# A change to a kernel

A Trainium2 kernel in raw Bass. Each change is traced through the code before it is run; then its result is given, and at the end why.

## The inputs

From the reference program:

~~~python
kernel_name = 'mk_vit_tower_postln_d1_tok_img1024_r4_8a078d'
~~~

The reference program's inputs, by name, type and shape:

~~~text
x: float32 [16, 3, 96, 96]
L0_tok_W: float32 [768, 256]
L0_attn_ln1_g: float32 [256]
L0_attn_ln1_b: float32 [256]
L0_attn_Wqkv: float32 [256, 768]
L0_attn_bqkv: float32 [768]
L0_attn_Wo: float32 [256, 256]
L0_attn_bo: float32 [256]
L0_attn_ln2_g: float32 [256]
L0_attn_ln2_b: float32 [256]
L0_attn_W1: float32 [256, 1024]
L0_attn_b1: float32 [1024]
L0_attn_W2: float32 [1024, 256]
L0_attn_b2: float32 [256]
L0_ffn_W1: float32 [8, 256, 1024]
L0_ffn_b1: float32 [8, 1024]
L0_ffn_W2: float32 [8, 1024, 256]
L0_ffn_b2: float32 [8, 256]
L0_ffn_Wr: float32 [256, 8]
L0_ffn_br: float32 [8]
~~~

## The kernel

This version passes the check below. Parts that the changes do not touch are left out, as marked.

~~~python
from contextlib import ExitStack
import numpy as np
import concourse.bass as bass
from concourse.bass import ds
from concourse import mybir
ALU = mybir.AluOpType
ACT = mybir.ActivationFunctionType
F32 = mybir.dt.float32
BF16 = mybir.dt.bfloat16
I32 = mybir.dt.int32
AX = mybir.AxisListType.X
P = 128
IMGS, SEQ, D, H, HD = 16, 36, 256, 16, 16
TOK = IMGS * SEQ
KT = D // P
TILES = [(t, min(P, TOK - t)) for t in range(0, TOK, P)]
NT = len(TILES)
PATCH_K = 3 * 16 * 16 // P
F = 1024
FT = F // P
E = 8
PAIRS = IMGS // 2
EARLY_IMGS = 2 * P // SEQ // 2 * 2
HG = 3
GROUPS = [(o, min(HG, H - o)) for o in range(0, H, HG)]
VW = HD + 1
HB = 3 * HG
OT_AT = 2 * HB * VW
HO = 2 * HB
CH = P
NCH = (TOK - E) // CH + E
EXP_W = KT * F + FT * D
ROW_W = D + 2
EPS = 1e-5
NEG = -1e30
def const_layout():
    at, out = 0, {}
    for name, w in (("ident", P), ("headmask", 4), ("cos", NT * HD), ("sin", NT * HD), ("before", P), ("ones", P),
                    ("vmask", H * VW), ("causal", 8 * SEQ), ("id64", 64), ("tokno", NT), ("thr", E * NT),
                    ("earlier", E * E), ("chunkno", (NCH + 1) * E), ("slotno", CH), ("eidx", E)):
        out[name] = (at, at + w)
        at += w
    return out, at
def shape_constants():
# ... lines 45 to 47 left out
    def put(name, a):
        lo, hi = lay[name]
        c[:, lo:hi] = np.broadcast_to(a, (P,) + a.shape[1:]).reshape(P, hi - lo)
    put("ident", np.eye(P))
    put("headmask", ((p[:, None] % 64) // HD == np.arange(4)[None, :]).astype(np.float32))
    inv = 1.0 / 10000.0 ** (np.arange(0, HD, 2, dtype=np.float32) / np.float32(HD))
    pos = ((p[:, None] + P * np.arange(NT)[None, :]) % SEQ).astype(np.float32)
    ang = pos[:, :, None] * np.concatenate([inv, inv]).astype(np.float32)[None, None, :]
    sign = np.where(np.arange(HD) < HD // 2, -1.0, 1.0)
    put("cos", np.cos(ang))
    put("sin", np.sin(ang) * sign)
    put("before", (p[:, None] < p[None, :]).astype(np.float32))
    put("ones", np.ones((P, P)))
    vm = (p[:, None] // SEQ == np.arange(H)[None, :] % HG).astype(np.float32)
    put("vmask", np.repeat(vm, VW, axis=1))
    q = p % 64
    ca = np.where((q[:, None] < SEQ) & (np.arange(SEQ)[None, :] > q[:, None]), NEG, 0.0)
    put("causal", np.tile(ca, (1, 8)))
    put("id64", (q[:, None] == np.arange(64)[None, :]).astype(np.float32))
    put("tokno", p[:, None] + P * np.arange(NT)[None, :] + 1.0)
    put("thr", np.tile(CH * np.arange(NT), E)[None, :])
    put("earlier", (np.arange(E)[None, :] < np.arange(E)[:, None]).astype(np.float32).reshape(1, -1))
    put("chunkno", np.repeat(np.arange(NCH + 1), E)[None, :])
    put("slotno", np.arange(CH)[None, :])
    put("eidx", np.arange(E)[None, :])
    return c
def tower(nc, xT_d, tokw_d, wqkv_d, wo_d, w1_d, w2_d, we_d, wr_d, b1_d, rows_d, cols_d, eb_d, const_d, out_d):
    ctx = ExitStack()
    with ctx:
        def sb(name, shape, dt=F32):
            return ctx.enter_context(nc.sbuf_tensor(name, shape, dt))
        def sem(name):
            return ctx.enter_context(nc.semaphore(name))
        lay, cw = const_layout()
        const = sb("const", [P, cw])
        def cst(name):
            return const[:, lay[name][0]:lay[name][1]]
        ident = cst("ident")
        xs_dram = nc.dram_tensor("chunk_rows", [(NCH + 1) * CH, ROW_W], F32, kind="Internal").ap()
        eb_dram = nc.dram_tensor("expert_bias_parts", [3, E * D], BF16, kind="Internal").ap()
        v_dram = nc.dram_tensor("v_scratch", [TOK, D], F32, kind="Internal").ap()
        RES = 2
        we = sb("expert_w", [P, E * EXP_W])
        early = we[:, RES * EXP_W:E * EXP_W]
        at = [0]
        def carve(n):
            at[0] += n
            assert at[0] <= (E - RES) * EXP_W
            return early[:, at[0] - n:at[0]]
        dif = carve(2 * H * SEQ).rearrange("p (b n) -> p b n", b=2)
        prob = carve(2 * H * SEQ).rearrange("p (b n) -> p b n", b=2)
        vb = carve(IMGS * HO * VW).rearrange("p (i o c) -> p i o c", i=IMGS, o=HO)
        vrep = carve(IMGS * D).rearrange("p (i c) -> p i c", i=IMGS)
        tokw = carve(PATCH_K * D).rearrange("p (k n) -> p k n", k=PATCH_K)
        wqkv = carve(KT * 3 * D).rearrange("p (k n) -> p k n", k=KT)
        assert at[0] <= 4 * EXP_W
        at[0] = 4 * EXP_W
        km_f = carve(KT * 4 * TOK)
        km = km_f.rearrange("p (t h n) -> p t h n", t=KT, h=4)
        xT = km_f[:, 0:PATCH_K * TOK].rearrange("p (k n) -> p k n", k=PATCH_K)
        wo = sb("wo", [P, KT, D])
        w1 = carve(KT * F).rearrange("p (k n) -> p k n", k=KT)
        w2 = sb("w2", [P, FT, D])
        wr = sb("wr", [P, KT, E])
        b1 = sb("b1", [P, E * FT])
        b1s = sb("b1s", [P, FT])
        rows = sb("rows", [P, 5 * D + E])
        cols = sb("cols", [P, 4 * KT + FT])
        res = sb("res", [P, NT, D])
        mid = sb("mid", [P, NT, D])
        pay = sb("pay", [P, NT, ROW_W])
        x2 = carve(NT * D).rearrange("p (i c) -> p i c", i=NT)
        nT = sb("nT", [P, KT, TOK])
        oT = nT
        bst = sb("bst", [P, NT, 6])
        mv = sb("mv", [P, NT, 2])
        nw = sb("nw", [P, 4, NT])
        scr = sb("scr", [P, 6336 + 2 * HO * HD])
        nrm = [x2, scr[:, 0:NT * D].rearrange("p (i c) -> p i c", i=NT), pay]
        qk = scr[:, 0:1024].rearrange("p (b n) -> p b n", b=2)
        ropec = scr[:, 1024:2048].rearrange("p (b n) -> p b n", b=2)
        ropes = scr[:, 2048:3072].rearrange("p (b n) -> p b n", b=2)
        vt = mid
        QTW = TOK + 32
        qT = scr[:, 3584:3584 + KT * QTW].rearrange("p (t n) -> p t n", t=KT)
        pT = scr[:, 4800:4800 + 1536].rearrange("p (b g n) -> p b g n", b=2, g=len(GROUPS))
        on = scr[:, 6336:6336 + 2 * HO * HD].rearrange("p (b n) -> p b n", b=2)
        xe = scr[:, 0:ROW_W]
        xeT = scr[:, ROW_W:ROW_W + D].rearrange("p (k n) -> p k n", k=KT)
        hidT = scr[:, 2304:2304 + FT * TOK].rearrange("p (k n) -> p k n", k=FT)
        gh = scr[:, 3072:3072 + F].rearrange("p (k n) -> p k n", k=FT)
        eh = scr[:, 3072 + F:3072 + 2 * F].rearrange("p (k n) -> p k n", k=FT)
        w1s = w2
        perm = nT[:, :, :].rearrange("p k n -> p (k n)")[:, 0:NT * CH].rearrange("p (i n) -> p i n", i=NT)
        ez = [res[:, b, :] for b in (0, 2)]
        eout = [res[:, b, :] for b in (1, 3)]
        xk = mid[:, :, :].rearrange("p i c -> p (i c)")
        ebr = scr[0:3, NT * D:NT * D + E * D // 2].bitcast(BF16)
        zero = pay[:, 0, :]
        est = sb("est", [P, 2, 16])
        eti = sb("eti", [P, 2], I32)
        EBP = E * D // P
        ebf = sb("ebf", [P, 3, EBP])
        ebp = sb("ebp", [P, 3, EBP], BF16)
        lg = sb("lg", [P, NT, E])
        lmax = sb("lmax", [P, NT])
        first = sb("first", [P, NT, E])
        gate = sb("gate", [P, NT])
        onehot = sb("onehot", [P, NT, E])
        onehotb = sb("onehotb", [P, NT, E], BF16)
        beforeb = sb("beforeb", [P, P], BF16)
        onesb = sb("onesb", [P, P], BF16)
        cnt = sb("cnt", [P, 4, E])
        tmp = sb("tmp", [P, (NCH + 1) * E])
        table = sb("table", [P, 1])
        meta = sb("meta", [P, NCH + 1])
        metai = sb("metai", [P, NCH + 2], I32)
        row = sb("row", [P, NT])
        rowi = sb("rowi", [P, NT], I32)
        mx = sb("mx", [P, 2, H])
        rinv = sb("rinv", [P, 2, HO])
        caus = sb("caus", [P, 8 * SEQ], BF16)
        id64 = sb("id64b", [P, 64], BF16)
        score = [ctx.enter_context(nc.psum_tensor(f"bank{b}{b + 1}", [P, 1024], F32)) for b in (0, 2)]
        bank = [score[b // 2][:, (b % 2) * 512:(b % 2 + 1) * 512] for b in range(4)]
        bank45 = ctx.enter_context(nc.psum_tensor("bank45", [P, 1024], F32))
        bank += [bank45[:, 0:512], bank45[:, 512:1024]]
        bank67 = ctx.enter_context(nc.psum_tensor("bank67", [P, 1024], F32))
        bank += [bank67[:, 0:512], bank67[:, 512:1024]]
        xt_in = [sem(f"xt_in{k}") for k in range(PATCH_K)]
        const_in = sem("const_in")
        rows_in = sem("rows_in")
        wqkv_in = sem("wqkv_in")
        mlp_in = sem("mlp_in")
        vt_out = [sem(f"vt_out{i}") for i in range(NT)]
        vrep_in = [sem(f"vrep_in{s}") for s in range(2)]
        out_st = sem("out_st")
        tok_mm = sem("tok_mm")
        res_ready = sem("res_ready")
        dve = sem("dve")
        pl = sem("pl")
        nrm_ready = [sem(f"nrm_ready{l}") for l in range(3)]
        nT_mm = [sem(f"nT_mm{l}") for l in range(3)]
        nT_ready = [sem(f"nT_ready{l}") for l in range(3)]
        qk_mm = sem("qk_mm")
        v_mm = sem("v_mm")
        qk_ready = sem("qk_ready")
        ropec_ready = sem("ropec_ready")
        ropes_ready = sem("ropes_ready")
        rope_ready = sem("rope_ready")
        vt_ready = sem("vt_ready")
        qkT_mm = sem("qkT_mm")
        qT_ready = sem("qT_ready")
        km_ready = sem("km_ready")
        qpad_ready = sem("qpad_ready")
        mask_ready = sem("mask_ready")
        vb_ready = sem("vb_ready")
        score_mm = sem("score_mm")
        dif_ready = sem("dif_ready")
        prob_ready = sem("prob_ready")
        pT_mm = sem("pT_mm")
        pT_ready = sem("pT_ready")
        av_mm = sem("av_mm")
        on_ready = sem("on_ready")
        oT_mm = sem("oT_mm")
        oT_ready = sem("oT_ready")
        mid_ready = sem("mid_ready")
        wo_mm = sem("wo_mm")
        x2_ready = sem("x2_ready")
        hx_ready = sem("hx_ready")
        up_mm = sem("up_mm")
        hid_ready = sem("hid_ready")
        down_mm = sem("down_mm")
        x3_ready = sem("x3_ready")
        we_in = [sem(f"we_in{e}") for e in range(E)]
        b1_in = sem("b1_in")
        eb_in = sem("eb_in")
        eb_split = sem("eb_split")
# ... lines 226 to 252 left out
        y_room = sem("y_room")
        eout_ready = sem("eout_ready")
        store_begun = sem("store_begun")
        eout_room = sem("eout_room")
        estep = [sem(f"estep{j}") for j in range(14)]
        block = ctx.enter_context(nc.Block())
        def inverse_root(eng, link, vh, y, a, b, var, fused=True):
            link(eng.tensor_scalar(vh, var, EPS, -0.5, ALU.add, ALU.mult))
            link(eng.tensor_scalar(y.bitcast(I32), vh.bitcast(I32), -0.5, float(0x5F3759DF - 0x40400000),
                                   ALU.mult, ALU.add))
            for _ in range(3):
                if fused and y.shape[1] == 1:
                    link(eng.scalar_tensor_tensor(out=b, in0=y, scalar=y, in1=vh, op0=ALU.mult, op1=ALU.mult))
                else:
                    link(eng.tensor_tensor(a, y, y, ALU.mult))
                    link(eng.tensor_tensor(b, a, vh, ALU.mult))
                if fused:
                    link(eng.scalar_tensor_tensor(out=y, in0=b, scalar=1.5, in1=y, op0=ALU.add, op1=ALU.mult))
                else:
                    link(eng.tensor_scalar(b, b, 1.5, None, ALU.add))
                    link(eng.tensor_tensor(y, b, y, ALU.mult))
        def chunks_in_use(eng):
            eng.wait_ge(meta_ready, 2)
            return eng.value_load(metai[0:1, NCH + 1:NCH + 2], min_val=1, max_val=NCH)
        @block.sync
        def _(sp):
            for k in range(PATCH_K):
                sp.dma_start(xT[:, k, :], xT_d[:, k, :]).then_inc(xt_in[k], 16)
                sp.dma_start(tokw[:, k, :], tokw_d[:, k, :]).then_inc(xt_in[k], 16)
            sp.dma_start(const[:, :], const_d).then_inc(const_in, 16)
            sp.dma_start(cols[:, :], cols_d).then_inc(const_in, 16)
            sp.dma_start(rows[:, :], rows_d.broadcast_to((P, 5 * D + E))).then_inc(rows_in, 16)
            sp.dma_start(wqkv[:, :, :], wqkv_d).then_inc(wqkv_in, 16)
            sp.dma_start(wo[:, :, :], wo_d).then_inc(mlp_in, 16)
            sp.dma_start(w1[:, :, :], w1_d).then_inc(mlp_in, 16)
            sp.dma_start(w2[:, :, :], w2_d).then_inc(mlp_in, 16)
            sp.dma_start(wr[:, :, :], wr_d).then_inc(mlp_in, 16)
            sp.dma_start(b1[:, :], b1_d).then_inc(b1_in, 16)
            sp.dma_start(ebf[:, 0, :], eb_d).then_inc(eb_in, 16)
            sp.wait_ge(zero_ready, 1)
            sp.dma_start(xs_dram.rearrange("(c p) d -> p c d", p=CH),
                         zero.rearrange("p (o d) -> p o d", o=1).broadcast_to((P, NCH + 1, ROW_W)))\
                .then_inc(rows_cleared, 16)
            for i, (t0, n) in enumerate(TILES):
                sp.wait_ge(vt_ready, i + 1)
                sp.dma_start(v_dram[t0:t0 + n, :], vt[0:n, i, :]).then_inc(vt_out[i], 16)
                if i in (2, NT - 1):
                    part = 0 if i == 2 else 1
                    lo, hi = (0, EARLY_IMGS) if part == 0 else (EARLY_IMGS, IMGS)
                    for t in range(2) if part == 0 else range(2, NT):
                        sp.wait_ge(vt_out[t], 16)
                    for j in range(HG):
                        sp.dma_start(vrep[SEQ * j:SEQ * (j + 1), lo:hi, :],
                                     v_dram.rearrange("(i k) c -> k i c", k=SEQ)[:, lo:hi, :])\
                            .then_inc(vrep_in[part], 16)
            for e in range(RES):
                sp.dma_start(we[:, e * EXP_W:(e + 1) * EXP_W], we_d[e]).then_inc(we_in[e], 16)
            sp.wait_ge(eb_split, 3)
            sp.dma_start(eb_dram.rearrange("s (p c) -> p s c", p=P), ebp[:, :, :]).then_inc(ebp_out, 16)
            sp.wait_ge(av_mm, PAIRS)
            sp.wait_ge(ebp_out, 16)
            for e in range(RES, E - 1):
                sp.dma_start(we[:, e * EXP_W:(e + 1) * EXP_W], we_d[e]).then_inc(we_in[e], 16)
            sp.wait_ge(oT_ready, PAIRS)
            sp.dma_start(ebr, eb_dram).then_inc(ebr_in, 16)
            sp.wait_ge(up_mm, 2 * FT)
            sp.wait_ge(hx_ready, NT)
            for e in range(E - 1, E):
                sp.dma_start(we[:, e * EXP_W:(e + 1) * EXP_W], we_d[e]).then_inc(we_in[e], 16)
            n_chunks = chunks_in_use(sp)
            sp.wait_ge(xs_out, 16 * NT)
            sp.dma_start(xk[:, ROW_W:2 * ROW_W], xs_dram[0:CH, :]).then_inc(x0_in, 16)
            sp.dma_start(xe, xs_dram[CH:2 * CH, :]).then_inc(xe_in, 16)
            with sp.Fori(2, NCH + 1) as c:
                with sp.If(c < n_chunks + 1):
                    sp.wait_ge(xeT_mm, c)
                    sp.wait_ge(xk_ready, c)
                    sp.dma_start(xe, xs_dram[ds(c * CH, CH), :]).then_inc(xe_in, 16)
        @block.tensor
        def _(pe):
            def transpose_tile(l, i):
                t0, n = TILES[i]
                b = bank[(1 if l == 2 else 5) + i % 2]
                pe.wait_ge(nrm_ready[l], i + 1)
                if i >= 2:
                    pe.wait_ge(nT_ready[l], i - 1)
                for k in range(KT):
                    last = pe.transpose(b[:, k * P:k * P + n], nrm[l][0:n, i, k * P:(k + 1) * P], ident[0:n, 0:n])
                last.then_inc(nT_mm[l], 1)
            def embed(i, k):
                t0, n = TILES[i]
                last = pe.matmul(bank[i][0:n, 0:D], xT[:, k, t0:t0 + n], tokw[:, k, :],
                                 start=(k == 0), stop=(k == PATCH_K - 1))
                if k == PATCH_K - 1:
                    last.then_inc(tok_mm, 1)
# ... lines 348 to 373 left out
            def project_v(i):
                t0, n = TILES[i]
                dst = bank[6 if i == NT - 1 else 2 * (i % 2) + 1]
                for k in range(KT):
                    last = pe.matmul(dst[0:n, 0:D], nT[:, k, t0:t0 + n], wqkv[:, k, 2 * D:3 * D],
                                     start=(k == 0), stop=(k == KT - 1))
                last.then_inc(v_mm, 1)
            def turn_qk(i):
                t0, n = TILES[i]
                pe.wait_ge(rope_ready, i + 1)
                if i == 0:
                    pe.wait_ge(res_ready, NT)
                else:
                    pe.wait_ge(qT_ready, i)
                    pe.wait_ge(km_ready, i)
                for j, dst in enumerate((bank[4][:, 0:P], bank[4][:, P:2 * P], bank[7][:, 0:P], bank[4][:, 2 * P:3 * P])):
                    last = pe.transpose(dst[:, 0:n], ropec[0:n, i % 2, j * P:(j + 1) * P], ident[0:n, 0:n])
                last.then_inc(qkT_mm, 1)
# ... lines 392 to 427 left out
            def turn_probs(p):
                pe.wait_ge(prob_ready, p + 1)
                if p >= 1:
                    pe.wait_ge(pT_ready, p)
                else:
                    pe.wait_ge(nT_ready[0], NT)
                    pe.wait_ge(qT_ready, NT)
                    pe.wait_ge(km_ready, NT)
                for g, (o, nh) in enumerate(GROUPS):
                    last = pe.transpose(bank45[0:nh * SEQ, g * P:(g + 1) * P],
                                        prob[:, p % 2, o * SEQ:(o + nh) * SEQ], ident)
                last.then_inc(pT_mm, 1)
# ... lines 440 to 453 left out
            def turn_out(p):
                pe.wait_ge(on_ready, p + 1)
                if p == PAIRS - 1:
                    pe.wait_ge(oT_ready, p)
                for k in range(KT):
                    last = pe.transpose(bank[6 + k][:, OT_AT:OT_AT + P], on[:, p % 2, k * P:(k + 1) * P], ident)
                last.then_inc(oT_mm, 1)
            def out_proj(i):
                t0, n = TILES[i]
                if i == 0:
                    pe.wait_ge(mlp_in, 64)
                    pe.wait_ge(dif_ready, PAIRS)
                if i == 3:
                    pe.wait_ge(pT_ready, PAIRS)
                pe.wait_ge(oT_ready, -(-(t0 + n) // (2 * SEQ)))
                for k in range(KT):
                    last = pe.matmul(bank[i][0:n, 0:D], oT[:, k, t0:t0 + n], wo[:, k, :],
                                     start=(k == 0), stop=(k == KT - 1))
                last.then_inc(wo_mm, 1)
# ... lines 473 to 500 left out
            HT = TOK // 2
# ... lines 502 to 527 left out
            def logits(i):
                t0, n = TILES[i]
                if i == 0:
                    pe.wait_ge(rows_in, 16)
                pe.matmul(bank[3][0:n, i * E:(i + 1) * E], cst("ones")[0:1, 0:n], rows[0:1, 5 * D:],
                          start=True, stop=False)
                pe.wait_ge(nT_ready[2], i + 1)
                for k in range(KT):
                    last = pe.matmul(bank[3][0:n, i * E:(i + 1) * E], nT[:, k, t0:t0 + n], wr[:, k, :],
                                     start=False, stop=(k == KT - 1))
                return last
# ... lines 539 to 551 left out
            def turn_rows(c):
                pe.wait_ge(xe_in, 16 * c)
                for k in range(KT):
                    last = pe.transpose(bank[5][:, k * P:(k + 1) * P], xe[:, k * P:(k + 1) * P], ident)
                last.then_inc(xeT_mm, 1)
            def expert_up(c, first=False):
                pe.wait_ge(xeT_ready, c + 1)
                for s in range(2):
                    pe.wait_ge(w1s_ready[s], c + 1)
                    if not first:
                        pe.wait_ge(gh_ready[s], c)
                    for j in range(4):
                        for k in range(KT):
                            at = (2 * s + k) * 512 + j * P
                            last = pe.matmul(bank[s][:, j * P:(j + 1) * P], w1s[:, at // D, at % D:at % D + P],
                                             xeT[:, k, :], start=(k == 0), stop=(k == KT - 1))
                    last.then_inc(eup_mm[s], 1)
            def expert_down(done, e, dst=bank[6], last_chunk=False):
                hidden, ready = (gh, gh_ready) if last_chunk else (eh, eh_ready)
                pe.wait_ge(ready[0], done)
                if not last_chunk:
                    pe.wait_ge(y_room, done)
                pe.matmul(dst[:, 0:D], onesb[0:3, :], ebr[:, ds(e * D, D)], start=True, stop=False)
                for j in range(FT):
                    if j == 4:
                        pe.wait_ge(ready[1], done)
                    last = pe.matmul(dst[:, 0:D], hidden[:, j, :], we[:, ds(e * EXP_W + KT * F + j * D, D)],
                                     start=False, stop=(j == FT - 1))
                last.then_inc(ey_mm, 1)
# ... lines 581 to 586 left out
            last.then_inc(xeT_mm, 1)
            n_chunks = chunks_in_use(pe)
            def expert_of(c):
                return pe.value_load(metai[0:1, ds(c, 1)], min_val=0, max_val=E - 1)
            pe.wait_ge(ebr_in, 16)
            for e in range(E):
# ... lines 593 to 597 left out
            expert_down(1, expert_of(0))
            with pe.Fori(2, NCH) as c:
                with pe.If(c < n_chunks):
                    expert_up(c)
                    turn_rows(c + 1)
                    expert_down(c, expert_of(c - 1))
            expert_down(n_chunks, expert_of(n_chunks - 1), bank[7], last_chunk=True)
        @block.vector
        def _(v):
            count = [0]
            def link(ins):
                count[0] += 1
                ins.then_inc(dve, 1)
                v.wait_ge(dve, count[0])
            seen = [0]
            def stats(src, i):
                n = TILES[i][1]
                seen[0] += 1
                link(v.bn_stats(bst[0:n, i, :], src[0:n, i, :]))
                v.bn_aggr(mv[0:n, i, :], bst[0:n, i, :]).then_inc(stat_ready, 1)
            def normalise(l, src, lo, hi, by_pool=0):
                if by_pool:
                    v.wait_ge(root_ready, by_pool)
                else:
                    v.wait_ge(stat_ready, seen[0])
                    vh, y, a, b = (nw[:, j, lo:hi] for j in range(4))
                    inverse_root(v, link, vh, y, a, b, mv[:, lo:hi, 1])
                for i in range(lo, hi):
                    n = TILES[i][1]
                    v.tensor_scalar(nrm[l][0:n, i, 0:D], src[0:n, i, :], mv[0:n, i, 0:1], nw[0:n, 1, i:i + 1],
                                    ALU.subtract, ALU.mult).then_inc(nrm_ready[l], 1)
            def empty_qk(i):
                n = TILES[i][1]
                v.wait_ge(qk_mm, i + 1)
                if i == 0:
                    v.wait_ge(rows_in, 16)
                if i >= 2:
                    v.wait_ge(ropec_ready, i - 1)
                v.tensor_tensor(qk[0:n, i % 2, :], bank[2 * (i % 2)][0:n, :], rows[0:n, 0:2 * D],
                                ALU.add).then_inc(qk_ready, 1)
            def empty_v(i):
                n = TILES[i][1]
                src = bank[6 if i == NT - 1 else 2 * (i % 2) + 1]
                v.wait_ge(v_mm, i + 1)
                v.tensor_tensor(vt[0:n, i, :], src[0:n, 0:D], rows[0:n, 2 * D:3 * D],
                                ALU.add).then_inc(vt_ready, 1)
            def rotate(i):
                n = TILES[i][1]
                v.wait_ge(qk_ready, i + 1)
                if i >= 2:
                    v.wait_ge(rope_ready, i - 1)
                q4 = qk[0:n, i % 2, :].rearrange("p (h a c) -> p h a c", a=2, c=HD // 2)
                s4 = ropes[0:n, i % 2, :].rearrange("p (h a c) -> p h a c", a=2, c=HD // 2)
                sn = cst("sin")[0:n, i * HD:(i + 1) * HD].rearrange("p (o a c) -> p o a c", o=1, a=2)
                for a in range(2):
                    last = v.tensor_tensor(s4[:, :, a, :], q4[:, :, 1 - a, :],
                                           sn[:, :, a, :].broadcast_to((n, 2 * H, HD // 2)), ALU.mult)
                last.then_inc(ropes_ready, 1)
            def mask_keys(i):
                t0, n = TILES[i]
                v.wait_ge(qkT_mm, i + 1)
                src = bank[7][:, 0:n].rearrange("p (o n) -> p o n", o=1).broadcast_to((P, 4, n))
                hm = cst("headmask").rearrange("p (h o) -> p h o", o=1).broadcast_to((P, 4, n))
                v.tensor_tensor(km[:, 0, :, t0:t0 + n], src, hm, ALU.mult).then_inc(km_ready, 1)
            link(v.memset(mv[:, :, :], 1.0))
            link(v.memset(onehotb[:, :, :], 0.0))
            for lo, hi in ((0, 1), (1, 3), (3, NT)):
                for i in range(lo, hi):
                    v.wait_ge(res_ready, i + 1)
                    stats(res, i)
                if lo < 3:
                    normalise(0, res, lo, hi)
            v.wait_ge(const_in, 32)
            for i in range(NT):
                empty_qk(i)
                if i == 0:
                    rotate(i)
                    normalise(0, res, 3, NT, by_pool=1)
                if i < NT - 1:
                    empty_v(i)
# ... lines 678 to 683 left out
            def soft_in(p):
                v.wait_ge(score_mm, p + 1)
                if p >= 2:
                    v.wait_ge(prob_ready, p - 1)
                s4 = score[p % 2][:, :].rearrange("p (b n) -> p b n", b=2)[:, :, 0:8 * SEQ]\
                    .rearrange("p b (h k) -> p b h k", k=SEQ)
                link(v.tensor_reduce(mx[:, p % 2, :].rearrange("p (b h) -> p b h", b=2), s4, AX, ALU.max))
                v.tensor_tensor(dif[:, p % 2, :].rearrange("p (b h k) -> p b h k", b=2, k=SEQ), s4,
                                mx[:, p % 2, :].rearrange("p (b h o) -> p b h o", b=2, o=1)
                                .broadcast_to((P, 2, 8, SEQ)), ALU.subtract).then_inc(dif_ready, 1)
            def soft_out(p):
                v.wait_ge(av_mm, p + 1)
# ... lines 696 to 703 left out
                for im in range(2):
                    r = slice(64 * im, 64 * im + 64)
                    last = v.tensor_tensor(
                        on[r, p % 2, :].rearrange("p (b o c) -> p b o c", b=2, c=HD), o4[r, :, im, :, 0:HD],
                        rinv[r, p % 2, :].rearrange("p (b h o) -> p b h o", b=2, o=1)
                        .broadcast_to((64, 2, HB, HD)), ALU.mult)
                last.then_inc(on_ready, 1)
            def add_x2(i):
                n = TILES[i][1]
                v.wait_ge(wo_mm, i + 1)
                v.wait_ge(mid_ready, i + 1)
                v.tensor_tensor(x2[0:n, i, :], bank[i][0:n, 0:D], mid[0:n, i, :], ALU.add).then_inc(x2_ready, 1)
                v.wait_ge(x2_ready, i + 1)
                stats(x2, i)
# ... lines 718 to 729 left out
            normalise(1, x2, 2, 3)
            for i in range(3, NT):
                add_x2(i)
            normalise(1, x2, 3, NT)
            v.wait_ge(rows_cleared, 16)
            for lo, hi in ((0, NT - 2), (NT - 2, NT - 1), (NT - 1, NT)):
                for i in range(lo, hi):
                    n = TILES[i][1]
                    v.wait_ge(down_mm, i + 1)
                    v.wait_ge(hx_ready, i + 1)
                    link(v.tensor_tensor(mid[0:n, i, :], bank[(4 + i) % 8][0:n, 0:D], res[0:n, i, :], ALU.add))
                    stats(mid, i)
                normalise(2, mid, lo, hi)
            lgb = [P, NT, E]
            v.tensor_copy(pay[:, :, D + 1], cst("tokno")).then_inc(pay_ready, 1)
            v.wait_ge(logit_mm, 1)
            full = NT - 1
            last_n = TILES[full][1]
            lgp = bank[3][:, 0:NT * E].rearrange("p (i e) -> p i e", e=E)
            link(v.tensor_reduce(lmax[:, :], lgp, AX, ALU.max))
            top = lmax[:, :].rearrange("p (i o) -> p i o", o=1).broadcast_to(lgb)
            link(v.tensor_tensor(first[:, :, :], lgp, top, ALU.is_equal))
            v.tensor_tensor(lg[:, :, :], lgp, top, ALU.subtract).then_inc(shift_ready, 1)
            eidx = cst("eidx").rearrange("p (o e) -> p o e", o=1).broadcast_to(lgb)
            link(v.scalar_tensor_tensor(out=first[:, :, :], in0=first[:, :, :], scalar=-float(E), in1=eidx,
                                        op0=ALU.mult, op1=ALU.add))
            link(v.tensor_reduce(row[:, :], first[:, :, :], AX, ALU.min))
            chosen = row[:, :].rearrange("p (i o) -> p i o", o=1).broadcast_to(lgb)
            v.tensor_tensor(onehotb[:, 0:full, :], first[:, 0:full, :], chosen[:, 0:full, :], ALU.is_equal)
            v.tensor_tensor(onehotb[0:last_n, full, :], first[0:last_n, full, :], chosen[0:last_n, full, :],
                            ALU.is_equal).then_inc(onehot_ready, 1)
            link(v.tensor_tensor(onehot[:, :, :], first[:, :, :], chosen, ALU.is_equal))
            v.wait_ge(expl_ready, 1)
            link(v.tensor_reduce(gate[:, :], lg[:, :, :], AX, ALU.add))
            v.reciprocal(pay[:, :, D], gate[:, :]).then_inc(pay_ready, 1)
            v.wait_ge(rank_mm, 1)
            ranks = bank[4][:, 0:NT * E].rearrange("p (i e) -> p i e", e=E)
            t5 = tmp[:, 0:E * NT].rearrange("p (e j) -> p e j", e=E)
            counts = bank[4][:, NT * E:(NT + 1) * E].rearrange("p (e o) -> p e o", o=1)
            link(v.tensor_tensor(t5, counts.broadcast_to((P, E, NT)), cst("thr").rearrange("p (e j) -> p e j", e=E),
                                 ALU.is_gt))
            link(v.tensor_reduce(cnt[:, 1, :], t5, AX, ALU.add))
            t8 = tmp[:, 0:E * E].rearrange("p (a b) -> p a b", a=E)
            link(v.tensor_tensor(t8, cnt[:, 1, :].rearrange("p (o e) -> p o e", o=1).broadcast_to((P, E, E)),
                                 cst("earlier").rearrange("p (a b) -> p a b", a=E), ALU.mult))
            link(v.tensor_reduce(cnt[:, 3, :], t8, AX, ALU.add))
            link(v.scalar_tensor_tensor(out=first[:, :, :],
                                        in0=cnt[:, 3, :].rearrange("p (o e) -> p o e", o=1).broadcast_to(lgb),
                                        scalar=float(CH), in1=ranks, op0=ALU.mult, op1=ALU.add))
            link(v.tensor_tensor(first[:, :, :], first[:, :, :], onehot[:, :, :], ALU.mult))
            link(v.tensor_reduce(row[:, :], first[:, :, :], AX, ALU.add))
            v.tensor_copy(rowi[:, :], row[:, :]).then_inc(row_ready, 1)
            v.wait_ge(logit_mm, 1)
            v.tensor_tensor(perm, row[:, :].rearrange("p (i o) -> p i o", o=1).broadcast_to((P, NT, CH)),
                            cst("slotno").rearrange("p (o n) -> p o n", o=1).broadcast_to((P, NT, CH)),
                            ALU.is_equal).then_inc(perm_ready, 1)
            link(v.tensor_tensor(cnt[:, 2, :], cnt[:, 3, :], cnt[:, 1, :], ALU.add))
            tc = tmp[:, :].rearrange("p (c e) -> p c e", e=E)
            link(v.tensor_tensor(tc, cnt[:, 2, :].rearrange("p (o e) -> p o e", o=1).broadcast_to((P, NCH + 1, E)),
                                 cst("chunkno").rearrange("p (c e) -> p c e", e=E), ALU.is_le))
            link(v.tensor_reduce(meta[:, :], tc, AX, ALU.add))
            v.tensor_scalar(metai[:, 0:NCH + 1], meta[:, :], float(E - 1), None, ALU.min).then_inc(meta_ready, 1)
            v.tensor_copy(metai[:, NCH + 1:NCH + 2], cnt[:, 2, E - 1:E]).then_inc(meta_ready, 1)
            n_chunks = chunks_in_use(v)
            def keep_rows(c):
                v.wait_ge(xeT_mm, c + 1)
                v.tensor_copy(xeT[:, :, :].rearrange("p k n -> p (k n)"), bank[5][:, 0:2 * P]).then_inc(xeT_ready, 1)
                v.tensor_copy(xk[:, ds(((c + 1) % 4) * ROW_W, ROW_W)], xe).then_inc(xk_ready, 1)
            def keep_hidden(done, before=None):
                for s in range(2):
                    v.wait_ge(gh_ready[s], done)
                    if before is not None and s == 0:
                        v.wait_ge(ey_mm, before)
                    v.tensor_copy(eh[:, 4 * s:4 * s + 4, :], gh[:, 4 * s:4 * s + 4, :]).then_inc(eh_ready[s], 1)
            def step(j, done, ins):
                ins.then_inc(estep[j], 1)
                v.wait_ge(estep[j], done)
            def finish(done, b=0):
                kept = (done % 4) * ROW_W
                at_step = [0]
                z, st = ez[b], est[:, b, :]
                def link_step(ins):
                    step(at_step[0], done, ins)
                    at_step[0] += 1
                if b == 0:
                    v.wait_ge(eout_room, done)
                v.wait_ge(ey_mm, done)
                v.scalar_tensor_tensor(out=z, in0=bank[6 + b][:, 0:D], scalar=xk[:, ds(kept + D, 1)],
                                       in1=xk[:, ds(kept, D)], op0=ALU.mult, op1=ALU.add).then_inc(y_room, 1)
                v.wait_ge(y_room, done + 1)
                link_step(v.bn_stats(st[:, 0:6], z))
                v.tensor_scalar(st[:, 12:13], xk[:, ds(kept + D + 1, 1)], 0.0, 2.0 * TOK, ALU.is_equal, ALU.mult)
                link_step(v.bn_aggr(st[:, 6:8], st[:, 0:6]))
                inverse_root(v, link_step, st[:, 8:9], st[:, 9:10], st[:, 10:11], st[:, 11:12], st[:, 7:8])
                v.scalar_tensor_tensor(out=eti[:, b:b + 1], in0=xk[:, ds(kept + D + 1, 1)], scalar=-1.0,
                                       in1=st[:, 12:13], op0=ALU.add, op1=ALU.add).then_inc(eout_ready, 1)
                v.tensor_scalar(eout[b], z, st[:, 6:7], st[:, 9:10], ALU.subtract, ALU.mult).then_inc(eout_ready, 1)
            v.sem_inc(y_room, 1)
            v.sem_inc(eout_room, 1)
            v.wait_ge(xeT_mm, 1)
            v.tensor_copy(xeT[:, :, :].rearrange("p k n -> p (k n)"), bank[5][:, 0:2 * P]).then_inc(xeT_ready, 1)
            v.sem_inc(xk_ready, 1)
            keep_rows(1)
            keep_hidden(1)
            keep_rows(2)
            v.wait_ge(x0_in, 16)
            with v.Fori(1, NCH) as c:
                with v.If(c < n_chunks):
                    with v.If(c + 1 < n_chunks):
                        keep_hidden(c + 1, before=c)
                        finish(c)
                        keep_rows(c + 2)
                    with v.Else():
                        finish(c)
                        finish(c + 1, 1)
        @block.scalar
        def _(a):
            def keep_tokens(i):
                n = TILES[i][1]
                a.wait_ge(tok_mm, i + 1)
                a.activation(res[0:n, i, :], bank[i][0:n, 0:D], ACT.Copy).then_inc(res_ready, 1)
            def affine_T(l, i, g, b):
                t0, n = TILES[i]
                a.wait_ge(nT_mm[l], i + 1)
                for k in range(KT):
                    last = a.activation(nT[:, k, t0:t0 + n], bank[5 + i % 2][:, k * P:k * P + n], ACT.Identity,
                                        scale=cols[:, g * KT + k:g * KT + k + 1],
                                        bias=cols[:, b * KT + k:b * KT + k + 1])
                last.then_inc(nT_ready[l], 1)
            def copy_qT(i):
                t0, n = TILES[i]
                a.wait_ge(qkT_mm, i + 1)
                for h in range(4):
                    a.activation(km[:, 1, h, t0:t0 + n], bank[4][:, 2 * P:2 * P + n], ACT.Copy,
                                 scale=cst("headmask")[:, h:h + 1])
                a.activation(qT[:, :, t0:t0 + n], bank[4][:, 0:2 * P].rearrange("p (t n) -> p t n", t=KT)[:, :, 0:n],
                             ACT.Copy).then_inc(qT_ready, 1)
            for i in range(NT - 1):
                keep_tokens(i)
            a.wait_ge(const_in, 32)
            affine_T(0, 0, 0, 1)
            keep_tokens(NT - 1)
            affine_T(0, 1, 0, 1)
            for i in range(NT):
                if i + 2 < NT:
                    affine_T(0, i + 2, 0, 1)
                if i >= 2:
                    copy_qT(i - 2)
            copy_qT(NT - 2)
            copy_qT(NT - 1)
            def exps(p):
                a.wait_ge(dif_ready, p + 1)
                if p >= 2:
                    a.wait_ge(pT_mm, p - 1)
                a.activation(prob[:, p % 2, :], dif[:, p % 2, :], ACT.Exp, scale=float(HD) ** -0.5)\
                    .then_inc(prob_ready, 1)
            def copy_pT(p):
                a.wait_ge(pT_mm, p + 1)
                if p >= 2:
                    a.wait_ge(av_mm, p - 1)
                full = len(GROUPS) - 1
                a.activation(pT[0:HG * SEQ, p % 2, 0:full, :].rearrange("p g n -> p (g n)"),
                             bank45[0:HG * SEQ, 0:full * P], ACT.Copy)
                nh = GROUPS[full][1]
                a.activation(pT[0:nh * SEQ, p % 2, full, :], bank45[0:nh * SEQ, full * P:(full + 1) * P],
                             ACT.Copy).then_inc(pT_ready, 1)
            def copy_oT(p):
                a.wait_ge(oT_mm, p + 1)
                src = bank67[:, :].rearrange("p (t n) -> p t n", t=KT)[:, :, OT_AT:OT_AT + P]\
                    .rearrange("p t (i q) -> p t i q", i=2)[:, :, :, 0:SEQ]
                dst = oT[:, :, 2 * p * SEQ:(2 * p + 2) * SEQ].rearrange("p t (i q) -> p t i q", i=2)
                a.activation(dst, src, ACT.Copy).then_inc(oT_ready, 1)
            for p in range(PAIRS + 3):
                if p >= 3:
                    copy_oT(p - 3)
                if 2 <= p <= PAIRS:
                    copy_pT(p - 1)
                if p < PAIRS:
                    exps(p)
                if p == 1:
                    copy_pT(0)
            HT = TOK // 2
            half_tiles = [-(-HT * (s + 1) // P) for s in range(2)]
            for i in range(half_tiles[0]):
                affine_T(1, i, 2, 3)
            for q in range(2 * FT):
                s, j = divmod(q, FT)
                if q == FT - 3:
                    for i in range(half_tiles[0], NT):
                        affine_T(1, i, 2, 3)
                a.wait_ge(up_mm, q + 1)
                a.activation(hidT[:, j, s * HT:(s + 1) * HT], bank[q % 4][:, 0:HT], ACT.Gelu,
# ... lines 922 to 929 left out
            a.activation(table[:, :], cst("ones")[:, 0:1], ACT.Gelu)
            n_chunks = chunks_in_use(a)
            def stage(s, e):
                a.activation(w1s[:, 4 * s:4 * s + 4, :].rearrange("p k n -> p (k n)"),
                             we[:, ds(e * EXP_W + s * KT * 512, KT * 512)], ACT.Copy).then_inc(w1s_ready[s], 1)
            def stage_bias(e):
                a.activation(b1s[:, :], b1[:, ds(e * FT, FT)], ACT.Copy).then_inc(b1s_ready, 1)
            def gelu(c, first):
                e = expert_of(c + 1)
# ... lines 939 to 950 left out
            def expert_of(c):
                return a.value_load(metai[0:1, ds(c, 1)], min_val=0, max_val=E - 1)
            a.wait_ge(b1_in, 16)
            for e in range(E):
                a.wait_ge(we_in[e], 16)
            for s in range(2):
                stage(s, expert_of(0))
            stage_bias(expert_of(0))
            gelu(0, True)
            with a.Fori(1, NCH) as c:
                with a.If(c < n_chunks):
                    gelu(c, False)
        @block.gpsimd
        def _(g):
            g.memset(zero, 0.0).then_inc(zero_ready, 1)
            g.wait_ge(const_in, 32)
            g.tensor_copy(beforeb[:, :], cst("before")).then_inc(bf_ready, 1)
            g.tensor_copy(onesb[:, :], cst("ones")).then_inc(bf_ready, 1)
            g.tensor_copy(caus[:, :], cst("causal")).then_inc(mask_ready, 1)
            g.tensor_copy(id64[:, :], cst("id64")).then_inc(mask_ready, 1)
            g.memset(qT[:, :, TOK:QTW], 0.0).then_inc(qpad_ready, 1)
            count = [0]
            def link(ins):
                count[0] += 1
                ins.then_inc(pl, 1)
                g.wait_ge(pl, count[0])
            def roots(lo, hi, stats):
                g.wait_ge(stat_ready, stats)
                vh, y, a, b = (nw[:, j, lo:hi] for j in range(4))
                inverse_root(g, link, vh, y, a, b, mv[:, lo:hi, 1], fused=False)
                g.sem_inc(root_ready, 1)
            roots(3, NT, NT)
            for i, (t0, n) in enumerate(TILES):
                g.wait_ge(qk_ready, i + 1)
                if i >= 2:
                    g.wait_ge(qkT_mm, i - 1)
                cs = cst("cos")[0:n, i * HD:(i + 1) * HD].rearrange("p (o c) -> p o c", o=1).broadcast_to((n, 2 * H, HD))
                g.tensor_tensor(ropec[0:n, i % 2, :].rearrange("p (h c) -> p h c", c=HD),
                                qk[0:n, i % 2, :].rearrange("p (h c) -> p h c", c=HD), cs, ALU.mult)\
                    .then_inc(ropec_ready, 1)
                g.wait_ge(ropec_ready, i + 1)
                g.wait_ge(ropes_ready, i + 1)
                g.tensor_tensor(ropec[0:n, i % 2, :], ropec[0:n, i % 2, :], ropes[0:n, i % 2, :],
                                ALU.add).then_inc(rope_ready, 1)
            R = HG * SEQ
            vm = cst("vmask")[0:R, :].rearrange("p (i o c) -> p i o c", i=1, c=VW)
            g.tensor_copy(vb[0:R, :, 0:H, HD], vm[:, :, :, HD].broadcast_to((R, IMGS, H)))
            g.memset(vb[0:R, :, H:HO, 0:HD], 0.0)
            g.memset(vb[0:R, :, H:HO, HD], 1.0).then_inc(vb_ready, 1)
            for p in range(PAIRS):
                if p == 0:
                    g.wait_ge(vrep_in[0], 16 * HG)
                if 2 * p == EARLY_IMGS:
                    g.wait_ge(vrep_in[1], 16 * HG)
                src = vrep[0:R, 2 * p:2 * p + 2, :].rearrange("p i (o c) -> p i o c", c=HD)
                g.tensor_tensor(vb[0:R, 2 * p:2 * p + 2, 0:H, 0:HD], src, vm[:, :, :, 0:HD].broadcast_to((R, 2, H, HD)), ALU.mult)\
                    .then_inc(vb_ready, 1)
            g.wait_ge(eb_in, 16)
            for s in range(3):
                g.tensor_copy(ebp[:, s, :], ebf[:, s, :]).then_inc(eb_split, 1)
                g.wait_ge(eb_split, s + 1)
                if s < 2:
                    g.tensor_tensor(ebf[:, s + 1, :], ebf[:, s, :], ebp[:, s, :], ALU.subtract).then_inc(eb_rest, 1)
                    g.wait_ge(eb_rest, s + 1)
            for i, (t0, n) in enumerate(TILES):
                g.wait_ge(res_ready, i + 1)
                g.tensor_tensor(mid[0:n, i, :], res[0:n, i, :], rows[0:n, 3 * D:4 * D], ALU.add).then_inc(mid_ready, 1)
            roots(0, 2, NT + 2)
            for i, (t0, n) in enumerate(TILES):
                g.wait_ge(x2_ready, i + 1)
                link(g.tensor_tensor(res[0:n, i, :], res[0:n, i, :], x2[0:n, i, :], ALU.add))
                g.tensor_tensor(res[0:n, i, :], res[0:n, i, :], rows[0:n, 4 * D:5 * D], ALU.add).then_inc(hx_ready, 1)
            g.wait_ge(row_ready, 1)
            g.wait_ge(pay_ready, 2)
            g.wait_ge(rows_cleared, 16)
            for i, (t0, n) in enumerate(TILES):
                g.indirect_dma_start(xs_dram, bass.IndirectOffsetOnAxis(rowi[0:n, i:i + 1], 0), pay[0:n, i, :], None)\
                    .then_inc(xs_out, 16)
            n_chunks = chunks_in_use(g)
            def store(done, b=0):
                g.wait_ge(eout_ready, 2 * done)
                g.sem_inc(store_begun, 1)
                g.indirect_dma_start(out_d, bass.IndirectOffsetOnAxis(eti[:, b:b + 1], 0), eout[b], None,
                                     bounds_check=TOK - 1, oob_is_err=False).then_inc(out_st, 16)
                if b == 0:
                    g.wait_ge(out_st, 16 * done)
                    g.sem_inc(eout_room, 1)
            store(1)
            with g.Fori(2, NCH + 1) as c:
                with g.If(c < n_chunks + 1):
                    with g.If(c < n_chunks):
                        store(c)
                    with g.Else():
                        store(c, 1)
            g.wait_ge(out_st, 16 * n_chunks)
def kernel(x, L0_tok_W, L0_attn_ln1_g, L0_attn_ln1_b, L0_attn_Wqkv, L0_attn_bqkv, L0_attn_Wo, L0_attn_bo,
           L0_attn_ln2_g, L0_attn_ln2_b, L0_attn_W1, L0_attn_b1, L0_attn_W2, L0_attn_b2, L0_ffn_W1, L0_ffn_b1,
           L0_ffn_W2, L0_ffn_b2, L0_ffn_Wr, L0_ffn_br):
    import concourse.bacc as bacc
    from concourse.bass_utils import run_bass_kernel_spmd
    def on_partitions(w):
        w = np.asarray(w)
        return w.reshape(-1, P, w.shape[-1]).transpose(1, 0, 2)
    heads = [t * 8 + half * 4 + h4 for half in range(2) for t in range(2) for h4 in range(4)]
    slot_cols = np.concatenate([np.arange(h * HD, (h + 1) * HD) for h in heads])
    qkv_cols = np.concatenate([np.arange(2 * D), 2 * D + slot_cols])
    patches = np.asarray(x).reshape(IMGS, 3, 6, 16, 6, 16).transpose(0, 1, 3, 5, 2, 4).reshape(TOK, 3 * 256).T
    w1e, w2e = np.asarray(L0_ffn_W1), np.asarray(L0_ffn_W2)
    experts = np.concatenate([w1e.reshape(E, KT, P, 2, F // 2).transpose(0, 2, 3, 1, 4).reshape(E, P, KT * F),
                              w2e.reshape(E, FT, P, D).transpose(0, 2, 1, 3).reshape(E, P, FT * D)], axis=2)
    rows = np.concatenate([np.asarray(L0_attn_bqkv)[qkv_cols], np.asarray(L0_attn_bo), np.asarray(L0_attn_b2),
                           np.asarray(L0_ffn_br)])[None, :]
    cols = np.concatenate([np.asarray(a).reshape(-1, P).T for a in
                           (L0_attn_ln1_g, L0_attn_ln1_b, L0_attn_ln2_g, L0_attn_ln2_b, L0_attn_b1)], axis=1)
    arrays = {
        "xT": on_partitions(patches), "tokw": on_partitions(L0_tok_W),
        "wqkv": on_partitions(np.asarray(L0_attn_Wqkv)[:, qkv_cols]),
        "wo": on_partitions(np.asarray(L0_attn_Wo)[slot_cols]), "w1": on_partitions(L0_attn_W1),
        "w2": on_partitions(L0_attn_W2), "we": experts, "wr": on_partitions(L0_ffn_Wr),
        "b1": np.asarray(L0_ffn_b1).reshape(E * FT, P).T, "rows": rows, "cols": cols,
        "eb": np.asarray(L0_ffn_b2).reshape(P, -1), "consts": shape_constants(),
    }
    nc = bacc.Bacc("TRN2", target_bir_lowering=False, num_devices=1)
    arrays = {k: np.ascontiguousarray(a) for k, a in arrays.items()}
    args = [nc.dram_tensor(k + "_in", a.shape, F32, kind="ExternalInput").ap() for k, a in arrays.items()]
    out = nc.dram_tensor("out", (TOK, D), F32, kind="ExternalOutput").ap()
    tower(nc, *args, out)
    r = run_bass_kernel_spmd(nc, [{k + "_in": a for k, a in arrays.items()}], core_ids=[0])
    return r.results[0]["out"].reshape(IMGS, SEQ, D)
~~~

## The check

Each version is built for the chip and then run in the instruction-level simulator with its race detector on. The run must end, and the outputs must be finite and agree with the reference within bounds. A version can fail by a data race, a semaphore race, a deadlock, NaN or inf, wrong values, a read of memory that it has not written, or a refusal by the build. The simulator fills memory that was never written with NaN and refuses most reads of bytes that still belong to an earlier tile.

## Change 1, to the kernel above

~~~diff
--- before.py
+++ after.py
@@ -140,12 +140,12 @@
         w1s = w2
         perm = nT[:, :, :].rearrange("p k n -> p (k n)")[:, 0:NT * CH].rearrange("p (i n) -> p i n", i=NT)
         ez = [res[:, b, :] for b in (0, 2)]
-        eout = [res[:, b, :] for b in (1, 3)]
+        eout = [res[:, b, :] for b in (1, 3, 4)]
         xk = mid[:, :, :].rearrange("p i c -> p (i c)")
         ebr = scr[0:3, NT * D:NT * D + E * D // 2].bitcast(BF16)
         zero = pay[:, 0, :]
         est = sb("est", [P, 2, 16])
-        eti = sb("eti", [P, 2], I32)
+        eti = sb("eti", [P, 3], I32)
         EBP = E * D // P
         ebf = sb("ebf", [P, 3, EBP])
         ebp = sb("ebp", [P, 3, EBP], BF16)
@@ -804,15 +804,17 @@
             def step(j, done, ins):
                 ins.then_inc(estep[j], 1)
                 v.wait_ge(estep[j], done)
-            def finish(done, b=0):
+            def finish(done, b=0, o=0):
                 kept = (done % 4) * ROW_W
                 at_step = [0]
                 z, st = ez[b], est[:, b, :]
                 def link_step(ins):
                     step(at_step[0], done, ins)
                     at_step[0] += 1
-                if b == 0:
+                if o == 0:
                     v.wait_ge(eout_room, done)
+                if o == 2:
+                    v.wait_ge(eout_ready, 2 * done)
                 v.wait_ge(ey_mm, done)
                 v.scalar_tensor_tensor(out=z, in0=bank[6 + b][:, 0:D], scalar=xk[:, ds(kept + D, 1)],
                                        in1=xk[:, ds(kept, D)], op0=ALU.mult, op1=ALU.add).then_inc(y_room, 1)
@@ -821,11 +823,12 @@
                 v.tensor_scalar(st[:, 12:13], xk[:, ds(kept + D + 1, 1)], 0.0, 2.0 * TOK, ALU.is_equal, ALU.mult)
                 link_step(v.bn_aggr(st[:, 6:8], st[:, 0:6]))
                 inverse_root(v, link_step, st[:, 8:9], st[:, 9:10], st[:, 10:11], st[:, 11:12], st[:, 7:8])
-                v.scalar_tensor_tensor(out=eti[:, b:b + 1], in0=xk[:, ds(kept + D + 1, 1)], scalar=-1.0,
+                v.scalar_tensor_tensor(out=eti[:, o:o + 1], in0=xk[:, ds(kept + D + 1, 1)], scalar=-1.0,
                                        in1=st[:, 12:13], op0=ALU.add, op1=ALU.add).then_inc(eout_ready, 1)
-                v.tensor_scalar(eout[b], z, st[:, 6:7], st[:, 9:10], ALU.subtract, ALU.mult).then_inc(eout_ready, 1)
+                v.tensor_scalar(eout[o], z, st[:, 6:7], st[:, 9:10], ALU.subtract, ALU.mult).then_inc(eout_ready, 1)
             v.sem_inc(y_room, 1)
             v.sem_inc(eout_room, 1)
+            v.sem_inc(eout_ready, 2)
             v.wait_ge(xeT_mm, 1)
             v.tensor_copy(xeT[:, :, :].rearrange("p k n -> p (k n)"), bank[5][:, 0:2 * P]).then_inc(xeT_ready, 1)
             v.sem_inc(xk_ready, 1)
@@ -840,8 +843,8 @@
                         finish(c)
                         keep_rows(c + 2)
                     with v.Else():
-                        finish(c)
-                        finish(c + 1, 1)
+                        finish(c, o=2)
+                        finish(c + 1, 1, 1)
         @block.scalar
         def _(a):
             def keep_tokens(i):
@@ -1027,21 +1030,22 @@
                 g.indirect_dma_start(xs_dram, bass.IndirectOffsetOnAxis(rowi[0:n, i:i + 1], 0), pay[0:n, i, :], None)\
                     .then_inc(xs_out, 16)
             n_chunks = chunks_in_use(g)
-            def store(done, b=0):
-                g.wait_ge(eout_ready, 2 * done)
+            def store(done, o=0):
+                g.wait_ge(eout_ready, 2 * done + 2)
                 g.sem_inc(store_begun, 1)
-                g.indirect_dma_start(out_d, bass.IndirectOffsetOnAxis(eti[:, b:b + 1], 0), eout[b], None,
+                g.indirect_dma_start(out_d, bass.IndirectOffsetOnAxis(eti[:, o:o + 1], 0), eout[o], None,
                                      bounds_check=TOK - 1, oob_is_err=False).then_inc(out_st, 16)
-                if b == 0:
+                if o == 0:
                     g.wait_ge(out_st, 16 * done)
                     g.sem_inc(eout_room, 1)
             store(1)
-            with g.Fori(2, NCH + 1) as c:
-                with g.If(c < n_chunks + 1):
-                    with g.If(c < n_chunks):
+            with g.Fori(2, NCH) as c:
+                with g.If(c < n_chunks):
+                    with g.If(c + 1 < n_chunks):
                         store(c)
                     with g.Else():
-                        store(c, 1)
+                        store(c, 2)
+                        store(c + 1, 1)
             g.wait_ge(out_st, 16 * n_chunks)
 def kernel(x, L0_tok_W, L0_attn_ln1_g, L0_attn_ln1_b, L0_attn_Wqkv, L0_attn_bqkv, L0_attn_Wo, L0_attn_bo,
            L0_attn_ln2_g, L0_attn_ln2_b, L0_attn_W1, L0_attn_b1, L0_attn_W2, L0_attn_b2, L0_ffn_W1, L0_ffn_b1,
~~~

### Trace

**Step 1. The hunks.**
- Buffers: `eout` gains `res[:, 4, :]`; `eti` grows from `[P, 2]` to `[P, 3]` I32.
- `finish` gains `o`. `eout_room` is awaited only for `o == 0`; `o == 2` waits `eout_ready >= 2 * done`. `b` still selects `ez`, `est` and bank 6 or 7.
- `finish` writes `eti[:, o:o + 1]` and `eout[o]`.
- Vector start: `v.sem_inc(eout_ready, 2)`.
- Vector Else: `finish(c, o=2)`, `finish(c + 1, 1, 1)`.
- Pool `store`: index `o`, threshold `2 * done + 2`; it waits for `out_st` and raises `eout_room` only for `o == 0`.
- Pool loop: `Fori(2, NCH)`, with the last two stores in the Else.

**Step 2. Shapes and space.** TOK = 576, so NT = 5 and `res[:, 4, :]` exists, with D = 256 columns on all 128 partitions. `eti` adds 4 bytes. The sized tensors come to about 204,072 bytes per partition (`we` 131,072, `scr` 27,648, `w2` 8,192, `const` 6,084 and the rest). The Trainium skill's SBUF page gives about 208 KiB usable, so roughly 8.8 KB remain. The column at `o = 2` starts 8 bytes into `eti`, aligned for int32. The operand kinds are unchanged: SBUF outputs on VectorE, an SBUF source and SBUF offsets for the Pool DMA.

**Step 3. Earlier users of `res[:, 4, :]`.** ScalarE writes it in `keep_tokens(4)`. Pool reads it for `mid`, then rewrites it up to `hx_ready` 5. VectorE reads it in `mid[0:n, i, :] = bank + res` after `wait_ge(hx_ready, i + 1)`, inside `link`. The expert phase comes later on VectorE. `ez` uses slots 0 and 2 and `eout` uses 1, 3 and 4, so nothing overlaps. Rows 64 to 127 of slot 4 are written by the full-height `tensor_scalar` before the store reads them.

**Step 4. Trip counts.** NCH = 568 // 128 + 8 = 12. Five chunks is the least that 576 rows can need, so n lies in 5..12.
- n = 5, VectorE: c = 1, 2, 3 run `finish(c)` with `o = 0`; c = 4 runs `finish(4, o=2)` and `finish(5, 1, 1)`. Pool: `store(1)`, `store(2)`, `store(3)`, then at c = 4 `store(4, 2)` and `store(5, 1)`.
- n = 12: VectorE reaches c = 11 and takes the Else. Pool's `Fori(2, 12)` also ends at 11 and issues `store(11, 2)` and `store(12, 1)`.

Would the unconditional `store(1)` read `eout[0]` while VectorE wrote `eout[2]`? Only at n = 2, which 576 tokens exclude.

**Step 5. Values of `eout_ready`.** It starts at 2. After `finish(d)` it is 2 + 2d, exactly the threshold of `store(d)`: 4 for the first, 2n for `store(n - 1)`, 2n + 2 for the last. `finish(n - 1, o=2)` waits for 2(n - 1). The preceding finishes give 2 + 2(n - 2) = 2n - 2, the same number, so the wait is met from VectorE's own completed instructions.

**Step 6. What did the removed room wait protect?** For chunk n - 1 it ordered three things.
- Reuse of `eout[0]` and `eti[:, 0]` after store n - 2: this chunk now writes index 2, used once.
- Reuse of `ez[0]`: the preceding `tensor_scalar(eout[o], z, ...)` carries an `eout_ready` increment, counted in 2n - 2.
- Reuse of `est[:, 0, :]`: its last readers are that same `tensor_scalar` and the `eti` instruction, and both increments are counted.

The new wait stands before `z` is written, so it closes the last two. Bank 6 remains under `ey_mm` and `y_room`.

**Step 7. The last chunk.** `finish(n, 1, 1)` uses `ez[1]`, bank 7, `est[:, 1, :]`, `eti[:, 1]` and `res[:, 3, :]`, each disjoint from chunk n - 1's. `estep[j]` reaches n only after n - 1, because each step waits. The `xk` slots are unchanged; n - 1 and n differ modulo 4.

**Step 8. Can a wait be met by the wrong increments?** `finish(n - 1)` may now run while Pool still sits in `store(n - 2)`, whose threshold is 2n - 2. VectorE adds nothing beyond 2n - 2 until its own wait sees 2n - 2, so that threshold already means `finish(n - 2)` is complete. For `store(n - 1)` at 2n, the increments of `finish(n)` come after those of `finish(n - 1)`. The PSUM page of the Trainium skill calls the VectorE queue strict FIFO, and the `estep` chain of `finish(n)` stands between them. The leading `sem_inc` of 2 precedes every finish in program order; 4 needs it plus both increments of `finish(1)`, since `finish(2)` waits on room given by `store(1)`.

**Step 9. Room chain.** `eout_room` starts at 1. `store(d)` with `o = 0` makes it d + 1 after `out_st >= 16 * d`. `finish(d)` waits for d up to n - 2, supplied by `store(n - 3)`. The final raise to n - 1 has no consumer. Pool waits on nothing that VectorE withholds, so no cycle appears.

**Step 10. Two stores in flight.** `store(n - 1, 2)` no longer waits before `store(n, 1)`. The DMA page of the Trainium skill warns that DMAs on one queue are not ordered and that partial counts say nothing when two share a semaphore. After both are issued the only wait is `out_st >= 16 * n_chunks`, which needs every increment. The earlier wait, 16(n - 2), passed before either was issued. The sources are slots 4 and 3.

Do the destinations in `out_d` collide? Each token has one expert and one row, so valid indices are unique. A cleared row gives -1 + 0 + 1152 = 1151, above `TOK - 1`, and is dropped. The row sets are disjoint. The five scatters into `xs_dram` already run together unordered, though without dropped rows, so some doubt remains about how a checker sees these footprints.

**Step 11. Hidden readers.** `store_begun` is still raised once per store, in order. Any consumer in `gelu` is left out; the printed counts do not change.

**Step 12. Weighing.** No certain fault was found. The riskiest access is `finish(n - 1)` overwriting `ez[0]` and `est[:, 0, :]` without the room wait; `v.wait_ge(eout_ready, 2 * done)` closes it. Next is the pair of overlapping scatters into `out_d`, closed by unique token indices and the final `out_st` wait. The forecast is a pass.

Verdict before the run: it passes the check (chance of passing: 86 in 100).

### Result

The version passed the check.

## Why change 1 passed

A near version failed with a data race:

~~~text
RaceCondition: Single-core race (core 0)
WRITE(res) without proper synchronization with prior op READ(res) which is DVE instruction #351, but this WRITE is only synchronized with DVE instructions through #349.
Prior Instruction I-1651 : DVE TensorScalarPtr out=[dt.float32@res_set+256:[[1280, 128], [1, 256]]] in=[dt.float32@res_set:[[1280, 128], [1, 256]], dt.float32@est_set+6:[[32, 128], [1, 1]], dt.float32@est_set+9:[[32, 128], [1, 1]]] op0=AluOpType.subtract reverse0=False op1=AluOpType.mult reverse1=False apply_transpose=False is_tensor_scalar_addr=False is_scalar_tensor_tensor=False is_tensor_tensor_scan=False negate_second_output=False  update:S[eout_ready]++1
[cut]
~~~

From that version to this one:

~~~diff
--- before.py
+++ after.py
@@ -814,4 +814,6 @@
                 if o == 0:
                     v.wait_ge(eout_room, done)
+                if o == 2:
+                    v.wait_ge(eout_ready, 2 * done)
                 v.wait_ge(ey_mm, done)
                 v.scalar_tensor_tensor(out=z, in0=bank[6 + b][:, 0:D], scalar=xk[:, ds(kept + D, 1)],
@@ -827,4 +829,5 @@
             v.sem_inc(y_room, 1)
             v.sem_inc(eout_room, 1)
+            v.sem_inc(eout_ready, 2)
             v.wait_ge(xeT_mm, 1)
             v.tensor_copy(xeT[:, :, :].rearrange("p k n -> p (k n)"), bank[5][:, 0:2 * P]).then_inc(xeT_ready, 1)
@@ -1029,5 +1032,5 @@
             n_chunks = chunks_in_use(g)
             def store(done, o=0):
-                g.wait_ge(eout_ready, 2 * done)
+                g.wait_ge(eout_ready, 2 * done + 2)
                 g.sem_inc(store_begun, 1)
                 g.indirect_dma_start(out_d, bass.IndirectOffsetOnAxis(eti[:, o:o + 1], 0), eout[o], None,
~~~

The easiest place to break is the step from `finish(n - 2)` to `finish(c, o=2)`. The latter skips `eout_room` but still has `b=0`, so it rewrites `ez[0]` and `est[:, 0, :]`. The former's last instruction reads both: `v.tensor_scalar(eout[o], z, st[:, 6:7], st[:, 9:10], ...)`.

The near version lacked the `o == 2` wait. Its message names that reader as DVE #351: input `res_set`, `est_set+6` and `+9`, output at `res_set+256`, which is `eout[0]`. The cut message does not identify the writer. Likely it is the `scalar_tensor_tensor` with `out=z` in the `o=2` finish, synchronised only through #349. From the message, the checker's rule for this VectorE pair is that a write on the same engine needs a wait or an explicit drain covering the earlier read.

Now `v.wait_ge(eout_ready, 2 * done)` supplies it. With `v.sem_inc(eout_ready, 2)`, n - 2 finishes give 2 + 2(n - 2) = 2n - 2, exactly 2(n - 1), so both final instructions of the previous finish are counted before `z` or `est` changes. Without the offset this wait could not be met. `store` moves to `2 * done + 2` to match. In the kernel before the change `eout_room`, raised after the store's `eout_ready` and `out_st` waits, gave this order indirectly.

The trace in hindsight. The forecast was right. Steps 5 and 6 decided it: they computed 2n - 2 and named reuse of `ez[0]` and `est[:, 0, :]`, the same `res` reuse the near version failed on. The recount agrees: 204,072 bytes, about 8,800 left, NCH 12, n from 5 to 12, dropped index 1151. The pass settles, for the simulator only, step 10's doubt about two scatters into `out_d` in flight together; no chip run is shown. Step 11 rested on left-out lines: any consumer of `store_begun` is unseen, and the pass shows only that the check found no fault there.

To carry over. When a change drops a buffer-room wait because the output moves to a fresh slot, check the scratch buffers that are still reused, and require a wait that covers their last reader on the same engine, directly or through another engine, or an explicit drain.
